# A change to a kernel

A Trainium2 kernel in Tile for eight cores. Each change is traced through the code before it is run; then its result is given, and at the end why.

## The inputs

From the reference program:

~~~python
kernel_name = 'mk_audio_tower_d1_tok_audfeat1024_r4_675259'
~~~

The reference program's inputs, by name, type and shape, before any split over the cores:

~~~text
x: bfloat16 [8, 750, 256]
L0_tok_W: bfloat16 [256, 768]
L0_tok_b: bfloat16 [256]
L0_attn_Wk: bfloat16 [256, 256]
L0_attn_Wq: bfloat16 [256, 256]
L0_attn_Wv: bfloat16 [256, 256]
L0_attn_Wp: bfloat16 [256, 256]
L0_attn_bp: bfloat16 [256]
L0_ffn_w1: bfloat16 [4, 256, 1024]
L0_ffn_b1: bfloat16 [4, 1024]
L0_ffn_w2: bfloat16 [4, 1024, 256]
L0_ffn_b2: bfloat16 [4, 256]
L0_ffn_wr: bfloat16 [256, 4]
L0_ffn_br: bfloat16 [4]
~~~

## The kernel

This version passes the check below.

~~~python
import numpy as np
import ml_dtypes
import concourse.bass as bass
import concourse.tile as tile
from concourse import mybir
BF = mybir.dt.bfloat16
F32 = mybir.dt.float32
ACT = mybir.ActivationFunctionType
ALU = mybir.AluOpType
AX = mybir.AxisListType
ENG = mybir.EngineType
T = 744
TS = [128, 128, 128, 128, 128, 104]
Q0 = [0, 384]
QN = [384, 360]
EXP_SET = "natural_log_exp_and_others"
GELU_SET = "gelu_and_others"
def input_shard_spec():
    return {"x": (("core_a", "core_b", "hbm"), None, None)}
def _consts():
    ident = np.eye(128, dtype=np.float32)
    mix = np.zeros((3, 128, 128), np.float32)
    onesp = np.zeros((3, 128, 128), np.float32)
    for k in range(3):
        for a in range(4):
            for b in range(4):
                if a != b:
                    mix[k, 32 * a, 32 * b + k] = 1.0
        for b in range(4):
            onesp[k, 0:4, 32 * b + k] = 1.0
    row0 = np.zeros((128, 128), np.float32)
    row0[0, :] = 1.0
    return np.concatenate([ident, row0, *mix, *onesp], axis=1).astype(ml_dtypes.bfloat16)
def _cf():
    p = np.arange(128)
    even = ((p % 32) < 16).astype(np.float32)
    tri = np.zeros((4, 4), np.float32)
    for e in range(4):
        for j in range(e):
            tri[e, j] = 1.0
    eps = np.full((128, 1), 1e-5, np.float32)
    hm = (p[:, None] // 16 == np.arange(8)[None, :]).astype(np.float32)
    return np.concatenate(
        [even[:, None], 1 - even[:, None], np.tile(tri.reshape(1, 16), (128, 1)), eps, hm], axis=1
    ).astype(np.float32)
def kernel(tc, ins, outs):
    nc = tc.nc
    out = outs[0]
    x = ins["x"]
    V, S, G, PE = nc.vector, nc.scalar, nc.gpsimd, nc.tensor
    cdram = nc.inline_tensor(_consts(), name="kconst_bf")
    cfdram = nc.inline_tensor(_cf(), name="kconst_f")
    with (
        tc.sbuf_pool(name="per", bufs=1) as per,
        tc.sbuf_pool(name="work", bufs=2) as work,
        tc.sbuf_pool(name="pp", bufs=3) as pp,
        tc.psum_pool(name="psS", bufs=3) as psS,
        tc.psum_pool(name="psO", bufs=1) as psO,
        tc.psum_pool(name="psM", bufs=1) as psM,
    ):
        cb = per.tile([128, 8, 128], BF, name="cb")
        cf = per.tile([128, 27], F32, name="cf")
        xs = per.tile([128, 6, 256], BF, name="xs")
        tw = per.tile([128, 2, 768], BF, name="tw")
        aw = per.tile([128, 4, 2, 256], BF, name="aw")
        w1 = [per.tile([128, 2, 1024], BF, name=f"w1_{e}") for e in range(4)]
        w2 = [per.tile([128, 8, 256], BF, name=f"w2_{e}") for e in range(4)]
        b1r = per.tile([32, 128], BF, name="b1r")
        b2r = per.tile([4, 256], BF, name="b2r")
        wr = per.tile([128, 2, 4], BF, name="wr")
        bb = per.tile([128, 2, 256], BF, name="bb")
        brb = per.tile([128, 4], BF, name="brb")
        xT = [per.tile([128, 2, 512], BF, name="xTa"), per.tile([128, 2, 384], BF, name="xTb")]
        twT = per.tile([128, 6, 256], BF, name="twT")
        awT = [per.tile([128, 2, 256], BF, name=f"awT{i}") for i in range(4)]
        h = [per.tile([128, 256], F32, name=f"h{i}") for i in range(6)]
        hn = [per.tile([128, 3, 256], BF, name=f"hn{i}") for i in range(2)]
        hnT = [per.tile([128, 2, 384], BF, name=f"hnT{i}") for i in range(2)]
        qT = [per.tile([128, 2, 384], BF, name=f"qT{i}") for i in range(2)]
        kT = [per.tile([128, 2, 2, 384], BF, name=f"kT{i}") for i in range(2)]
        v1 = [per.tile([128, 3, 16, 17], BF, name=f"v1_{i}") for i in range(2)]
        b1c = per.tile([128, 32], F32, name="b1c")
        gpad = per.tile([128, 32], BF, name="gpad")
        cg = per.tile([128, 256], BF, name="cg")
        dmat = per.tile([128, 3, 256], BF, name="dmat")
        y = [per.tile([128, 3, 256], BF, name=f"y{i}") for i in range(2)]
        yT = [per.tile([128, 2, 384], BF, name=f"yT{i}") for i in range(2)]
        xnT = [per.tile([128, 2, 384], BF, name=f"xnT{i}") for i in range(2)]
        gt = [per.tile([128, 3, 4], F32, name=f"gt{i}") for i in range(2)]
        gp = [per.tile([128, 4, 32], BF, name=f"gp{i}") for i in range(2)]
        ot = [per.tile([128, 3, 256], BF, name=f"ot{i}") for i in range(2)]
        hT = [[per.tile([128, 8, 384], BF, name=f"hT{e}")] for e in range(4)]
        rcs = [per.tile([128, 2, 3, 8, 1], F32, name=f"rc{i}") for i in range(2)]
        flag = [per.tile([1, 1], mybir.dt.int32, name=f"flag{i}") for i in range(2)]
        every = per.tile([128, 8, 6, 256], BF, name="every")
        nc.sync.dma_start(xs[:, 0:4, :], x[0, 0:512, :].rearrange("(t p) d -> p t d", p=128))
        nc.scalar.dma_start(tw[:], ins["L0_tok_W"][:, :].rearrange("(c p) d -> p c d", p=128))
        nc.sync.dma_start(cb[:, 0:2, :], cdram[:, 0:256].rearrange("p (k c) -> p k c", c=128))
        for i, n in ((0, "Wq"), (1, "Wk"), (2, "Wv"), (3, "Wp")):
            eng = nc.scalar if i % 2 == 0 else nc.sync
            eng.dma_start(aw[:, i, :, :], ins["L0_attn_" + n][:, :].rearrange("(c p) d -> p c d", p=128))
        V.memset(bb[:], 0.0)
        G.dma_start(cf[:], cfdram[:, :])
        nc.sync.dma_start(bb[0:1, 0, :], ins["L0_tok_b"][:].unsqueeze(0))
        nc.sync.dma_start(xs[:, 4, :], x[0, 512:640, :])
        nc.sync.dma_start(xs[0:110, 5, :], x[0, 640:750, :])
        nc.sync.dma_start(bb[0:1, 1, :], ins["L0_attn_bp"][:].unsqueeze(0))
        nc.sync.dma_start(b1r[:], ins["L0_ffn_b1"][:, :].rearrange("e (m p) -> (e m) p", p=128))
        nc.sync.dma_start(wr[:], ins["L0_ffn_wr"][:, :].rearrange("(c p) e -> p c e", p=128))
        nc.sync.dma_start(brb[:], ins["L0_ffn_br"][:].unsqueeze(0).broadcast_to([128, 4]))
        for e in range(4):
            nc.sync.dma_start(w1[e][:], ins["L0_ffn_w1"][e, :, :].rearrange("(c p) h -> p c h", p=128))
        nc.sync.dma_start(b2r[:], ins["L0_ffn_b2"][:, :])
        nc.sync.dma_start(cb[:, 2:8, :], cdram[:, 256:1024].rearrange("p (k c) -> p k c", c=128))
        for e in range(4):
            nc.sync.dma_start(w2[e][:], ins["L0_ffn_w2"][e, :, :].rearrange("(m p) d -> p m d", p=128))
        ident = cb[:, 0, :]
        row0 = cb[:, 1, :]
        onesc = per.tile([128, 1], BF, name="onesc")
        V.memset(onesc[:], 1.0)
        V.memset(v1[0][:, :, :, 16:17], 1.0)
        V.memset(v1[1][:, :, :, 16:17], 1.0)
        G.memset(cg[:], 0.0)
        G.memset(gp[0][:], 0.0)
        G.memset(gp[1][:], 0.0)
        G.memset(ot[1][:, 2, :], 0.0)
        V.memset(rcs[0][:], 1.0)
        V.memset(rcs[1][:], 1.0)
        man = tc.manual_schedule(engines={ENG.PE, ENG.Activation})
        man.__enter__()
        S.preload_act_table_set(EXP_SET)
        def big(dt=F32, n=512):
            return psS.tile([128, 2, n], dt, name="S", tag="S")
        def misc(shape, dt=F32):
            return psM.tile(shape, dt, name="m", tag="m")
        def xpose_x(g):
            tl = range(0, 4) if g == 0 else range(4, 6)
            p = big(BF, 1024)
            for c in range(2):
                for k, i in enumerate(tl):
                    n = 128 if i < 5 else 110
                    PE.transpose(p[:, c, k * 128:k * 128 + n], xs[0:n, i, c * 128:(c + 1) * 128], ident[0:n, 0:n])
            w = 512 if g == 0 else 238
            if g == 0:
                V.tensor_copy(xT[0][:, 0, :], p[:, 0, 0:w])
                S.copy(xT[0][:, 1, :], p[:, 1, 0:w])
            else:
                V.tensor_copy(xT[1][:, :, 0:128], xT[0][:, :, 384:512])
                V.tensor_copy(xT[1][:, :, 128:128 + w], p[:, :, 0:w])
        def xpose_tw():
            p = big(BF, 1024)
            for o in range(2):
                for k in range(6):
                    PE.transpose(p[:, o, k * 128:(k + 1) * 128], tw[:, o, k * 128:(k + 1) * 128], ident)
            V.tensor_copy(twT[:, :, 0:128], p[:, 0, 0:768].rearrange("p (k o) -> p k o", k=6))
            S.copy(twT[:, :, 128:256], p[:, 1, 0:768].rearrange("p (k o) -> p k o", k=6))
        def xpose_aw(w0, e0, e1):
            p = big(BF, 1024)
            for m in range(2):
                for o in range(2):
                    for c in range(2):
                        PE.transpose(p[:, m, (c * 2 + o) * 128:(c * 2 + o + 1) * 128], aw[:, w0 + m, o, c * 128:(c + 1) * 128], ident)
            for m, e in ((0, e0), (1, e1)):
                dst, src = awT[w0 + m][:].rearrange("p c q -> p (c q)"), p[:, m, 0:512]
                if e == "v":
                    V.tensor_copy(dst, src)
                else:
                    S.copy(dst, src)
        def conv(hf, w):
            p = [psS.tile([128, 4, 256], F32, name="S", tag="S")]
            st = work.tile([128, 3, 6], F32, name="st")
            mv = work.tile([128, 3, 2], F32, name="mv")
            rs = work.tile([128, 3], F32, name="rs")
            if hf == 1:
                V.memset(mv[:], 1.0)
            for k in range(3):
                n = TS[3 * hf + k]
                pk = p[0][0:n, k, :]
                PE.matmul(pk, row0[:, 0:n], bb[:, 0, :], start=True, stop=False)
                for j in range(3):
                    for c in range(2):
                        t0 = k * 128 + 3 * j
                        PE.matmul(pk, xT[hf][:, c, t0:t0 + n], twT[:, j * 2 + c, :], start=False, stop=(j == 2 and c == 1))
                V.bn_stats(st[0:n, k, :], pk)
                V.bn_aggr(mv[0:n, k, :], st[0:n, k, :])
            S.activation(rs[:], mv[:, :, 1], ACT.Ln, bias=cf[:, 18:19])
            S.activation(rs[:], rs[:], ACT.Exp, scale=-0.5)
            for k in range(3):
                n = TS[3 * hf + k]
                V.tensor_scalar(hn[hf][0:n, k, :], p[0][0:n, k, :], mv[0:n, k, 0:1], rs[0:n, k:k + 1], op0=ALU.subtract, op1=ALU.mult)
            for k in range(3):
                n = TS[3 * hf + k]
                if hf == 0:
                    S.copy(h[k][:], p[0][:, k, :])
                else:
                    V.tensor_copy(h[3 + k][0:n, :], p[0][0:n, k, :])
        def xpose(dst, src, hf, psum):
            for c in range(2):
                for k in range(3):
                    n = TS[3 * hf + k]
                    PE.transpose(psum[:, c, k * 128:k * 128 + n], src[0:n, k, c * 128:(c + 1) * 128], ident[0:n, 0:n])
            V.tensor_copy(dst[:, :, 0:QN[hf]], psum[:, :, 0:QN[hf]])
        def qk(hf):
            n = QN[hf]
            for hg in range(2):
                p = big()
                for w in range(2):
                    for c in range(2):
                        PE.matmul(p[:, w, 0:n], awT[w][:, c, hg * 128:(hg + 1) * 128], hnT[hf][:, c, 0:n], start=(c == 0), stop=(c == 1))
                if hf == 0:
                    S.copy(qT[hf][:, hg, 0:n], p[:, 0, 0:n])
                    V.tensor_scalar(kT[hf][:, hg, 0, 0:n], p[:, 1, 0:n], cf[:, 0:1], None, op0=ALU.mult)
                    S.activation(kT[hf][:, hg, 1, 0:n], p[:, 1, 0:n], ACT.Copy, scale=cf[:, 1:2])
                else:
                    V.tensor_copy(qT[hf][:, hg, 0:n], p[:, 0, 0:n])
                    V.tensor_scalar(kT[hf][:, hg, 0, 0:n], p[:, 1, 0:n], cf[:, 0:1], None, op0=ALU.mult)
                    V.tensor_scalar(kT[hf][:, hg, 1, 0:n], p[:, 1, 0:n], cf[:, 1:2], None, op0=ALU.mult)
        def vproj(hf):
            p = psS.tile([128, 4, 256], F32, name="S", tag="S")
            for k in range(3):
                n = TS[3 * hf + k]
                for c in range(2):
                    PE.matmul(p[0:n, k, :], hnT[hf][:, c, k * 128:k * 128 + n], awT[2][:, c, :], start=(c == 0), stop=(c == 1))
                V.tensor_copy(v1[hf][0:n, k, :, 0:16], p[0:n, k, :].rearrange("p (h d) -> p h d", h=16))
        UNITS = [
            [[(0, 0, 384)], [(1, 128, 256), (2, 256, 128)]],
            [[(0, 0, 360)], [(1, 0, 360)], [(2, 0, 360)], [(3, 0, 360)], [(4, 128, 232), (5, 256, 104)]],
        ]
        po_t = {}
        def unit_qk(hf, hg, pr, u):
            par, s0 = pr // 2, 2 * (pr % 2)
            st = big()
            for a in range(2):
                off = 0
                for (kt, qo, n) in UNITS[hf][u]:
                    sp, kn = 32 * (s0 + a), TS[kt]
                    PE.matmul(
                        st[0:kn, a, off:off + n],
                        kT[kt // 3][sp:sp + 32, hg, par, (kt % 3) * 128:(kt % 3) * 128 + kn],
                        qT[hf][sp:sp + 32, hg, qo:qo + n],
                        start=True, stop=True, tile_position=(sp, 0), skip_group_check=True,
                    )
                    off += n
            return st
        def unit_exp(hf, u, st, P):
            off = 0
            for (kt, qo, n) in UNITS[hf][u]:
                kn = TS[kt]
                S.activation(P[0:kn, :, kt, qo:qo + n], st[0:kn, :, off:off + n], ACT.Exp, scale=0.25)
                off += n
                if kt >= 3 * hf:
                    G.affine_select(
                        P[0:kn, :, kt, qo:qo + kn], P[0:kn, :, kt, qo:qo + kn],
                        pattern=[[0, 2], [1, kn]], compare_op=ALU.is_ge, fill=0.0, base=0, channel_multiplier=-1,
                    )
        def av(hf, hg, pr, P):
            par, s0 = pr // 2, 2 * (pr % 2)
            if (hf, hg) not in po_t:
                po_t[hf, hg] = psO.tile([128, 3, 136], F32, name="po", tag="po")
            po = po_t[hf, hg]
            for a in range(2):
                hl = 2 * (s0 + a) + par
                for qt in range(3):
                    g = hf * 3 + qt
                    n = TS[g]
                    for kt in range(g + 1):
                        kn = TS[kt]
                        PE.matmul(
                            po[0:n, qt, hl * 17:hl * 17 + 17],
                            P[0:kn, a, kt, qt * 128:qt * 128 + n],
                            v1[kt // 3][0:kn, kt % 3, hg * 8 + hl, :],
                            start=(kt == 0), stop=(kt == g), skip_group_check=True,
                        )
        def norm(hf, hg):
            po = po_t[hf, hg]
            pv = po[:].rearrange("p t (h d) -> p t h d", d=17)
            rc = rcs[hf][:, hg]
            for (a, b, n) in ([(0, 3, 128)] if hf == 0 else [(0, 2, 128), (2, 3, 104)]):
                V.reciprocal(rc[0:n, a:b], pv[0:n, a:b, :, 16:17])
                V.tensor_tensor(
                    y[hf][0:n, a:b, hg * 128:(hg + 1) * 128].rearrange("p t (h d) -> p t h d", d=16),
                    pv[0:n, a:b, :, 0:16], rc[0:n, a:b].broadcast_to([n, b - a, 8, 16]), op=ALU.mult)
        def check(hf):
            r = rcs[hf][:].rearrange("p a b c d -> p (a b c d)")
            mm = work.tile([128, 2], F32, name="mm")
            ok = work.tile([128, 2], F32, name="ok")
            bad = work.tile([128, 1], BF, name="bad")
            V.tensor_reduce(mm[:, 0:1], r, axis=AX.X, op=ALU.max)
            V.tensor_reduce(mm[:, 1:2], r, axis=AX.X, op=ALU.min)
            V.tensor_scalar(ok[:, 0:1], mm[:, 0:1], 1e20, None, op0=ALU.is_le)
            V.tensor_scalar(ok[:, 1:2], mm[:, 1:2], 1e-30, ok[:, 0:1], op0=ALU.is_ge, op1=ALU.mult)
            V.tensor_scalar(bad[:], ok[:, 1:2], -1.0, 1.0, op0=ALU.mult, op1=ALU.add)
            pf = misc([1, 1])
            PE.matmul(pf[:], bad[:], onesc[:], start=True, stop=True)
            V.tensor_copy(flag[hf][:], pf[:])
        def safe_attention(hf):
            wk = [min(384, T - 384 * b) for b in range(hf + 1)]
            with tc.For_i(0, 8, 1) as hl:
                for hg in range(2):
                    qm = work.tile([128, 384], BF, name="qm")
                    V.tensor_scalar(qm[:], qT[hf][:, hg, :], cf[:, bass.ds(hl + 19, 1)], None, op0=ALU.mult)
                    for qt in range(3):
                        g = 3 * hf + qt
                        n = TS[g]
                        st = big()
                        for b in range(hf + 1):
                            w = min(wk[b], 128 * (g + 1) - 384 * b)
                            for par in range(2):
                                PE.matmul(st[0:n, b, 0:w], qm[:, qt * 128:qt * 128 + n], kT[b][:, hg, par, 0:w],
                                          start=(par == 0), stop=(par == 1))
                        nk = min(T, 128 * (g + 1))
                        sc = work.tile([128, 768], F32, name="sc")
                        for b in range(hf + 1):
                            w = min(wk[b], nk - 384 * b)
                            V.tensor_copy(sc[0:n, 384 * b:384 * b + w], st[0:n, b, 0:w])
                        G.affine_select(sc[0:n, 128 * g:128 * g + n], sc[0:n, 128 * g:128 * g + n], pattern=[[-1, n]],
                                        compare_op=ALU.is_ge, fill=-3e38, base=0, channel_multiplier=1)
                        mx = work.tile([128, 1], F32, name="mx")
                        V.tensor_reduce(mx[0:n], sc[0:n, 0:nk], axis=AX.X, op=ALU.max)
                        V.tensor_scalar(sc[0:n, 0:nk], sc[0:n, 0:nk], mx[0:n], None, op0=ALU.subtract)
                        pq = work.tile([128, 768], BF, name="pq")
                        S.activation(pq[0:n, 0:nk], sc[0:n, 0:nk], ACT.Exp, scale=0.25)
                        pt = psS.tile([128, 8, 128], BF, name="S", tag="S")
                        for kt in range(g + 1):
                            kn = TS[kt]
                            PE.transpose(pt[0:kn, kt, 0:n], pq[0:n, 128 * kt:128 * kt + kn], ident[0:n, 0:n])
                        ptb = work.tile([128, 6, 128], BF, name="ptb")
                        if g == 5:
                            V.tensor_copy(ptb[:, 0:5, 0:n], pt[:, 0:5, 0:n])
                            V.tensor_copy(ptb[0:104, 5, 0:n], pt[0:104, 5, 0:n])
                        else:
                            V.tensor_copy(ptb[:, 0:g + 1, 0:n], pt[:, 0:g + 1, 0:n])
                        po = psO.tile([128, 17], F32, name="po", tag="po")
                        for kt in range(g + 1):
                            kn = TS[kt]
                            PE.matmul(po[0:n, :], ptb[0:kn, kt, 0:n], v1[kt // 3][0:kn, kt % 3, bass.ds(hl + 8 * hg, 1), :].rearrange("p h d -> p (h d)"), start=(kt == 0), stop=(kt == g))
                        rq = work.tile([128, 1], F32, name="rq")
                        V.reciprocal(rq[0:n], po[0:n, 16:17])
                        V.tensor_scalar(y[hf][0:n, qt, bass.ds(hl * 16 + 128 * hg, 16)], po[0:n, 0:16], rq[0:n], None, op0=ALU.mult)
        def guard(hf):
            nonlocal man
            man.__exit__(None, None, None)
            rv = nc.values_load(flag[hf][:], min_val=0, max_val=128)
            with tc.If(rv != 0, preferred_fallthrough_block=False):
                safe_attention(hf)
            man = tc.manual_schedule(engines={ENG.PE, ENG.Activation})
            man.__enter__()
        def proj(hf):
            pt = misc([128, 2, 384], BF)
            xpose(yT[hf], y[hf], hf, pt)
            st = work.tile([128, 3, 6], F32, name="st")
            mv = work.tile([128, 3, 2], F32, name="mv")
            rs = work.tile([128, 3], F32, name="rs")
            if hf == 1:
                V.memset(mv[:], 1.0)
            p = psS.tile([128, 4, 256], F32, name="S", tag="S")
            for k in range(3):
                i = 3 * hf + k
                n = TS[i]
                PE.matmul(p[0:n, k, :], row0[:, 0:n], bb[:, 1, :], start=True, stop=False)
                for c in range(2):
                    PE.matmul(p[0:n, k, :], yT[hf][:, c, k * 128:k * 128 + n], awT[3][:, c, :], start=False, stop=(c == 1))
                V.tensor_tensor(h[i][0:n, :], p[0:n, k, :], h[i][0:n, :], op=ALU.add)
                V.bn_stats(st[0:n, k, :], h[i][0:n, :])
                V.bn_aggr(mv[0:n, k, :], st[0:n, k, :])
            S.activation(rs[:], mv[:, :, 1], ACT.Ln, bias=cf[:, 18:19])
            S.activation(rs[:], rs[:], ACT.Exp, scale=-0.5)
            xn = work.tile([128, 3, 256], BF, name="xn")
            for k in range(3):
                i = 3 * hf + k
                n = TS[i]
                V.tensor_scalar(xn[0:n, k, :], h[i][0:n, :], mv[0:n, k, 0:1], rs[0:n, k:k + 1], op0=ALU.subtract, op1=ALU.mult)
            return xn
        def xn_xpose(hf, xn):
            pt = misc([128, 2, 384], BF)
            xpose(xnT[hf], xn, hf, pt)
        def router(hf):
            lg = work.tile([128, 3, 4], F32, name="lg")
            if hf == 1:
                V.memset(lg[:], 0.0)
            pl = misc([128, 3, 4])
            for k in range(3):
                n = TS[3 * hf + k]
                for c in range(2):
                    PE.matmul(pl[0:n, k, :], xnT[hf][:, c, k * 128:k * 128 + n], wr[:, c, :], start=(c == 0), stop=(c == 1))
            for (a, b, n) in ([(0, 3, 128)] if hf == 0 else [(0, 2, 128), (2, 3, 104)]):
                V.tensor_tensor(lg[0:n, a:b, :], pl[0:n, a:b, :], brb[0:n].unsqueeze(1).broadcast_to([n, b - a, 4]), op=ALU.add)
            cmp = work.tile([128, 3, 4, 4], F32, name="cmp")
            eq = work.tile([128, 3, 4, 4], F32, name="eq")
            sel = work.tile([128, 3, 4], F32, name="sel")
            sm = work.tile([128, 3, 1], F32, name="sm")
            sl_ = work.tile([128, 3, 4], F32, name="sl_")
            lj = lg[:].unsqueeze(2).broadcast_to([128, 3, 4, 4])
            le = lg[:].unsqueeze(3).broadcast_to([128, 3, 4, 4])
            tri = cf[:, 2:18].rearrange("p (a b) -> p a b", a=4).unsqueeze(1).broadcast_to([128, 3, 4, 4])
            V.tensor_tensor(cmp[:], lj, le, op=ALU.is_gt)
            V.tensor_tensor(eq[:], lj, le, op=ALU.is_equal)
            V.tensor_tensor(eq[:], eq[:], tri, op=ALU.mult)
            V.tensor_tensor(cmp[:], cmp[:], eq[:], op=ALU.add)
            V.tensor_reduce(sel[:], cmp[:], axis=AX.X, op=ALU.add)
            V.tensor_scalar(sel[:], sel[:], 1.5, None, op0=ALU.is_lt)
            V.tensor_tensor(sl_[:], sel[:], lg[:], op=ALU.mult)
            V.tensor_reduce(sm[:], sl_[:], axis=AX.X, op=ALU.add)
            V.scalar_tensor_tensor(lg[:], lg[:], 2.0, sm[:].broadcast_to([128, 3, 4]), op0=ALU.mult, op1=ALU.subtract)
            return lg, sel
        def gates(hf, lg, sel):
            th = work.tile([128, 3, 4], F32, name="th")
            S.activation(th[:], lg[:], ACT.Tanh, scale=0.5)
            V.tensor_scalar(th[:], th[:], 0.5, 0.5, op0=ALU.mult, op1=ALU.add)
            V.tensor_tensor(gt[hf][:], th[:], sel[:], op=ALU.mult)
            V.tensor_copy(gp[hf][:, :, 0:3], gt[hf][:].rearrange("p t e -> p e t"))
        def base(hf):
            p = misc([128, 128], BF)
            PE.transpose(p[:], gp[hf][:].rearrange("p a b -> p (a b)"), ident)
            gT = work.tile([128, 128], BF, name="gT")
            V.tensor_copy(gT[:], p[:])
            for k in range(3):
                n = TS[3 * hf + k]
                p2 = misc([128, 256])
                PE.matmul(p2[:], gT[:], dmat[:, k, :], start=True, stop=True)
                V.tensor_tensor(h[3 * hf + k][0:n, :], p2[0:n, :], h[3 * hf + k][0:n, :], op=ALU.add)
        def expert_consts():
            pc = misc([128, 256])
            for e in range(4):
                for m in range(8):
                    PE.matmul(pc[32 * e:32 * e + 1, :], gpad[:, e * 8 + m:e * 8 + m + 1], w2[e][:, m, :], start=(m == 0), stop=(m == 7), tile_position=(0, 32 * e))
            for e in range(4):
                V.tensor_copy(cg[32 * e:32 * e + 1, :], pc[32 * e:32 * e + 1, :])
            for k in range(3):
                pd = misc([128, 256])
                PE.matmul(pd[:], cb[:, 2 + k, :], cg[:], start=True, stop=False)
                PE.matmul(pd[:], cb[0:4, 5 + k, :], b2r[:], start=False, stop=True)
                V.tensor_copy(dmat[:, k, :], pd[:])
        def b1prep():
            pb = misc([128, 32], BF)
            PE.transpose(pb[:], b1r[:], ident[0:32, 0:32])
            V.tensor_copy(b1c[:], pb[:])
        def ffn1(hf, e, mp):
            qn = QN[hf]
            p = big()
            for a in range(2):
                m = 2 * mp + a
                for c in range(2):
                    PE.matmul(p[:, a, 0:qn], w1[e][:, c, m * 128:(m + 1) * 128], xnT[hf][:, c, 0:qn], start=(c == 0), stop=(c == 1))
            for a in range(2):
                m = 2 * mp + a
                S.activation(hT[e][0][:, m, 0:qn], p[:, a, 0:qn], ACT.Gelu, bias=b1c[:, e * 8 + m:e * 8 + m + 1])
        def ffn2(hf, e, k, alt=False):
            i = 3 * hf + k
            n = TS[i]
            p = psO.tile([128, 256], F32, name="po", tag="po") if alt else misc([128, 256])
            for m in range(8):
                PE.matmul(p[0:n, :], hT[e][0][:, m, k * 128:k * 128 + n], w2[e][:, m, :], start=(m == 0), stop=(m == 7))
            o = h[i][0:n, :] if e < 3 else ot[hf][0:n, k, :]
            V.scalar_tensor_tensor(o, p[0:n, :], gt[hf][0:n, k, e:e + 1], h[i][0:n, :], op0=ALU.mult, op1=ALU.add)
        xpose_x(0)
        xpose_tw()
        xpose_aw(0, "v", "s")
        conv(0, None)
        xpose_aw(2, "s", "s")
        pt = big(BF, 1024)
        xpose(hnT[0], hn[0], 0, pt)
        qk(0)
        vproj(0)
        fillers = []
        def fill(n=1):
            for _ in range(n):
                if fillers:
                    fillers.pop(0)()
        pend = []
        def flush():
            while pend:
                pend.pop(0)()
        def attn_block(hf, hg, d, nfill):
            prs = (2 * d, 2 * d + 1)
            nkt = 3 * hf + 3
            Ps = [pp.tile([128, 2, nkt, 384], BF, name="P", tag="P") for _ in prs]
            for u in range(len(UNITS[hf])):
                sts = [unit_qk(hf, hg, pr, u) for pr in prs]
                for st, P in zip(sts, Ps):
                    unit_exp(hf, u, st, P)
                if u == 0:
                    flush()
                fill(nfill)
            for pr, P in zip(prs, Ps):
                pend.append(lambda hf=hf, hg=hg, pr=pr, P=P: av(hf, hg, pr, P))
            if d == 1:
                pend.append(lambda hf=hf, hg=hg: norm(hf, hg))
        fillers += [lambda: xpose_x(1), lambda: conv(1, None), lambda: xpose(hnT[1], hn[1], 1, big(BF, 1024)),
                    lambda: qk(1), lambda: vproj(1), b1prep]
        for hg in range(2):
            for d in range(2):
                attn_block(0, hg, d, 1)
        pend.append(lambda: check(0))
        fill(99)
        state = {}
        def f_proj(hf):
            state["xn"] = proj(hf)
        def f_router(hf):
            state["r"] = router(hf)
        attn_block(1, 0, 0, 1)
        guard(0)
        fillers += [lambda: f_proj(0), lambda: xn_xpose(0, state["xn"]), lambda: f_router(0)]
        fill(99)
        S.preload_act_table_set(GELU_SET)
        S.activation(gpad[:], b1c[:], ACT.Gelu)
        gates(0, *state["r"])
        for e in range(4):
            for mp in range(4):
                ffn1(0, e, mp)
        S.preload_act_table_set(EXP_SET)
        fillers += [expert_consts, lambda: base(0)]
        fillers += [lambda e=e, k=k: ffn2(0, e, k) for e in range(4) for k in range(3)]
        attn_block(1, 0, 1, 1)
        attn_block(1, 1, 0, 1)
        attn_block(1, 1, 1, 1)
        flush()
        check(1)
        fill(99)
        guard(1)
        f_proj(1)
        xn_xpose(1, state["xn"])
        S.preload_act_table_set(GELU_SET)
        for mp in range(4):
            ffn1(1, 0, mp)
            if mp == 0:
                f_router(1)
        gates(1, *state["r"])
        base(1)
        for e in range(1, 4):
            for mp in range(4):
                ffn1(1, e, mp)
                if mp < 3:
                    ffn2(1, e - 1, mp, alt=mp % 2 == 0)
        for k in range(3):
            ffn2(1, 3, k, alt=k % 2 == 0)
        man.__exit__(None, None, None)
        with tc.collective(replica_groups=[list(range(8))], shared_outs=[every[:]], sems=2) as cc:
            for hf in range(2):
                inc = cc.remote_dma_broadcast_einops(
                    every[:, :, 3 * hf:3 * hf + 3, :].rearrange("p r t d -> p r (t d)"),
                    ot[hf][:].rearrange("p t d -> p (t d)"),
                    remote_sem=cc.sems[hf], repeat="R p c -> S p R c")
                cc.wait_inc(cc.sems[hf], inc, acquire=[every[:]])
        for i in range(6):
            n = TS[i]
            nc.sync.dma_start(out[:, i * 128:i * 128 + n, :].rearrange("r p d -> p r d"), every[0:n, :, i, :])
~~~

## The check

Each version is built for the chip and then run in the instruction-level simulator with its race detector on. The run must end, and the outputs must be finite and agree with the reference within bounds. A version can fail by a data race, a semaphore race, a deadlock, NaN or inf, wrong values, a read of memory that it has not written, or a refusal by the build. The simulator fills memory that was never written with NaN and refuses most reads of bytes that still belong to an earlier tile. Tile gives a tile its slot at its first write; tiles of one tag take their slots in the order in which the code first writes them, while other ready work may be reordered; a deadlock over slots is found when the kernel is built. The race detector takes semaphore waits and drains, with what follows from them, as order. Queue order serves between TensorE's matmuls and transposes, except in the row-tile case below; on another engine it does not order a compute instruction's write after an earlier compute instruction's read, whatever the distance. It also counts as data races, when nothing orders them, two engines on one PSUM bank and 32-partition quadrant, reads included; two matmuls from different row tiles of one tiling mode into one bank and quadrant; and two Pool instructions in which different Q7 cores both read or both write the same 16 partitions, the cores being counted from each operand's start partition. A wait on an engine's compute instruction covers its earlier compute instructions. Most reads of SBUF or PSUM bytes last written under another tensor's name are refused, padding included.

## Change 1, to the kernel above

~~~diff
--- before.py
+++ after.py
@@ -341,7 +341,7 @@
             nonlocal man
             man.__exit__(None, None, None)
             rv = nc.values_load(flag[hf][:], min_val=0, max_val=128)
-            with tc.If(rv != 0, preferred_fallthrough_block=False):
+            with tc.If(rv < 1000, preferred_fallthrough_block=False):
                 safe_attention(hf)
             man = tc.manual_schedule(engines={ENG.PE, ENG.Activation})
             man.__enter__()
~~~

### Trace

1. The diff has one hunk, in `guard(hf)`: `tc.If(rv != 0, ...)` becomes `tc.If(rv < 1000, ...)`. It touches no buffer, bank, tag or semaphore directly. It changes when `safe_attention(hf)` runs; that body touches `qT`, `kT`, `v1`, `y`, work tiles `qm/sc/mx/pq/ptb/rq`, and PSUM tags `S` and `po`.

2. Which way does the branch go? `rv = nc.values_load(flag[hf][:], min_val=0, max_val=128)`. The flag is a sum of 128 bad bits, so it is at most 128, and 128 < 1000. The body therefore runs at both guards, hf=0 and hf=1. Under the old condition it ran only with a nonzero flag, when a row sum's reciprocal fell out of range. The body was already built and scheduled, so its slots and instruction forms are not new to the build.

3. Is the hf=0 run legal in its slots? Before `guard(0)`, `attn_block(1, 0, 0, 1)` flushes the hf=0 av, norm and check at u=0. The av calls for (1,0) are only pending, so `po_t[1, 0]` does not yet exist and the single `po` slot is free after `norm(0, 1)`. The `S` tiles of the five units have been read by `unit_exp`. No slot is held across the branch.

4. Values at hf=0. For hl=0, `cf[:, 19]` is hm column 0, ones on partitions 0..15. Summing over par adds the even and odd halves of k, so the product gives head 0. In the fast path head hl = 2*(s0+a)+par sits at partitions 32*(s0+a)+16*par = 16*hl, the same place. At hl=7 the mask covers 112..127, cf column 26, the last of 27. `v1` index hl+8*hg reaches 15, and the y columns at hl*16+128*hg end at 256. All agree with the fast path.

5. Coverage at hf=0: g=0 has w=128, nk=128; g=2 has w=384, nk=384. `sc[0:n, 0:nk]` is fully written before the affine_select and the max. The diagonal keeps p-j >= 0, which is causal; the fill -3e38 minus a modest maximum stays finite and Exp gives 0. `qT[0]` is written over 0:384. hf=0 closes with y recomputed to equal values up to rounding.

6. PSUM sharing inside the body: `st` is two banks, `pt` 2 KiB, `po` 68 bytes; they are separate live tiles, so they share no bank. PE writes followed by V reads are dependencies on the same tile, which get semaphores. The Pool select is in place on equal partitions, so each core stays on its own 16.

7. Now hf=1, `guard(1)`. The first instruction is `V.tensor_scalar(qm[:], qT[hf][:, hg, :], ...)`, with the whole 384 columns read. Who writes `qT[1]`? Only `qk(1)`: n = QN[1] = 360, `V.tensor_copy(qT[hf][:, hg, 0:n], p[:, 0, 0:n])`, for hg=0 and hg=1. Columns 360..383 of each hg, 24 bf16 or 48 bytes per partition, have no writer. `qT1` is its own name in `per` with bufs=1, and no memset names it.

8. Do those columns matter to the result? The matmuls take `qm[:, qt * 128:qt * 128 + n]`; at qt=2, n=104, the slice is 256..359. The unwritten part never reaches y, so outputs themselves stay clean. The read nevertheless happens: the multiply reads never-written bytes, even where the mask is 0. The check fails on reading memory not written.

9. Other hf=1 extents. `kT[1]` is read to w=128, 256, 360; all written. At g=5 nk=744 = 384+360, and the select covers 640..743. `pt` at g=5 is copied as 0:5 on 128 rows and 104 rows of slot 5; each transposed slot holds n=104 columns. `v1[1]` uses 104 rows for kt=5. These close: only the `qm` read overreaches.

10. Weighing: no fault precedes `guard(1)`. The fault there is the read of `qT[1][:, hg, 360:384]`, present on every schedule because no writer exists and the branch is always taken. What keeps a pass possible is that those columns are never used, should the read itself go unremarked. Forecast: the run stops at the hf=1 guard on a read of never-written memory.

Verdict before the run: it reads memory that it has not written, or goes out of bounds (chance of passing: 20 in 100).

### Result

The version read memory that it had not written, or went out of bounds.

~~~text
concourse.bass_interp.WorkerFailure: Worker process crashed during simulation: 8 (exit code 1)
Worker 8 raised RuntimeError: Attempt to read data for sbuf tensor qT1_148 (id: 42) accessed memory that's partially uninitialized
~~~

## Trying a fix

Step 7 found this fault. The message's qT1 is its qT[1], read at guard(1); the partly uninitialized bytes are columns 360..383 of each hg, beyond QN[1] = 360. The multiply into qm must stop at QN[hf], since matmuls use no column past that.

~~~diff
--- before.py
+++ after.py
@@ -299,5 +299,5 @@
                 for hg in range(2):
                     qm = work.tile([128, 384], BF, name="qm")
-                    V.tensor_scalar(qm[:], qT[hf][:, hg, :], cf[:, bass.ds(hl + 19, 1)], None, op0=ALU.mult)
+                    V.tensor_scalar(qm[:, 0:QN[hf]], qT[hf][:, hg, 0:QN[hf]], cf[:, bass.ds(hl + 19, 1)], None, op0=ALU.mult)
                     for qt in range(3):
                         g = 3 * hf + qt
~~~

For hf=1 the multiply reads 360 written columns, and the last query slice is 256..359, so every matmul column of qm is written. For hf=0 the bound stays 384. No buffer is added. The kT, sc, pt and v1 extents close at g=3, 4 and 5. The remaining risk is a race or value fault in the rest of the hf=1 loop, which had not yet run in full. Chance of passing: 88 in 100.

The patched version passed the check.

The run confirms that bounding the read at `QN[hf]` suffices: the build, the race detector and the value check accept the version with the branch taken at both guards; it was not run on a chip. The patch cures the fault, since the unwritten columns are no longer read. It adds no order and gives up no part of the change. The printed code shows no other place to mend.

## Why change 1 failed

The rule comes from the check as stated: memory never written may not be read by a VectorE instruction such as this multiply, whether or not the result is used. Before the change the same full-width read stood behind `rv != 0`. With the test's inputs the flag was evidently zero, so the branch was not taken and the line did not run.

On a chip, stale bytes would land only in `qm[:, 360:384]`, which no matmul reads, and a VectorE multiply is per element. By the code only the checker objects; a chip was not run.

The trace in hindsight. The forecast was right. Step 7 decided it, and step 8 rightly separated the refused read from the unused result.

Step 3 is false in "No slot is held across the branch": the two `P` tiles of `attn_block(1, 0, 0, 1)` keep two of the three `pp` slots until the pending `av` calls read them after `guard(0)`. The body of the branch takes no tile of tag `P`, so the slots that it needs, tags `S` and `po` included, are free as the step says.

Step 9's extents recount correctly: 384 + 360 = 744 and 640 to 743.

The result settles step 10's doubt whether an unused read would go unremarked: it is refused. The pass of the patched version, with the branch taken, also supports in the simulator what steps 3 to 6 conclude about the body's slots, values and sharing.

To carry over. When a change makes a rarely taken branch always run, check every full-width read inside it against the extent its writers fill, especially for the short second half of a split sequence.
